# A change to a kernel

A Trainium2 kernel in Tile for eight cores. Each change is traced through the code before it is run; then its result is given, and at the end why.

## The reference

~~~python
import numpy as np
import jax
import jax.numpy as jnp
def _softmax(x, axis=-1):
    return jax.nn.softmax(x, axis=axis)
def _gelu(x):
    return jax.nn.gelu(x, approximate=True)
def _silu(x):
    return jax.nn.silu(x)
def _sigmoid(x):
    return jax.nn.sigmoid(x)
def _layernorm(x, axis=-1, eps=1e-05):
    m = jnp.mean(x, axis=axis, keepdims=True)
    v = jnp.var(x, axis=axis, keepdims=True)
    return (x - m) / jnp.sqrt(v + eps)
def _scatter_add(tgt, idx, src, axis=0):
    return tgt.at[idx].add(src)
def _segment_sum(src, seg, n):
    return jax.ops.segment_sum(src, seg, n)
kernel_name = 'mk_sandwich_d1_jaxref_r8_9cdc19'
def setup_float32(seed: int=0):
    np.random.seed(seed)
    _w = jnp.asarray
    def _L0_attn_setup():
        import jax, jax.numpy as jnp
        import numpy as np
        EPS = 1e-08
        def rms_norm(x, scale):
            d = x.shape[-1]
            norm = jnp.linalg.norm(x, ord=2, axis=-1, keepdims=True)
            rms = norm * d ** (-0.5)
            return scale * (x / (rms + EPS))
        key = jax.random.key(0)
        ks = jax.random.split(key, 4)
        B, N, C, H = (2, 256, 128, 16)
        hd = C // H
        x = jax.random.normal(ks[0], (B, N, C), dtype=jnp.float32)
        Wqkv = jax.random.normal(ks[1], (C, 3 * C), dtype=jnp.float32) * C ** (-0.5)
        Wproj = jax.random.normal(ks[2], (C, C), dtype=jnp.float32) * C ** (-0.5)
        bproj = jnp.zeros((C,), dtype=jnp.float32)
        q_scale = jnp.ones((hd,), dtype=jnp.float32)
        k_scale = jnp.ones((hd,), dtype=jnp.float32)
        return {'x': x, 'Wqkv': Wqkv, 'Wproj': Wproj, 'bproj': bproj, 'q_scale': q_scale, 'k_scale': k_scale}
    _L0_attn_in = _L0_attn_setup()
    def _L0_ffn_setup():
        import jax, jax.numpy as jnp
        import numpy as np
        E, K = (8, 2)
        DM, DE = (128, 352)
        B, S = (1, 256)
        EPS = 1e-06
        def _rmsnorm(x, w):
            var = jnp.mean(jnp.square(x), axis=-1, keepdims=True)
            return x * jax.lax.rsqrt(var + EPS) * w
        key = jax.random.key(0)
        kx, kg, k1, k2, k3 = jax.random.split(key, 5)
        def kaiming_uniform(k, shape, fan_in):
            bound = 1.0 / np.sqrt(fan_in)
            return jax.random.uniform(k, shape, jnp.float32, -bound, bound)
        return {'x': jax.random.normal(kx, (B, S, DM), jnp.float32), 'gate_w': kaiming_uniform(kg, (E, DM), DM), 'rms_w': jnp.ones((DM,), jnp.float32), 'W1': kaiming_uniform(k1, (E, DE, DM), DE * DM), 'W2': kaiming_uniform(k2, (E, DE, DM), DE * DM), 'W3': kaiming_uniform(k3, (E, DM, DE), DM * DE)}
    _L0_ffn_in = _L0_ffn_setup()
    _d = {'L0_attn_x': _L0_attn_in['x'], 'L0_attn_Wqkv': _L0_attn_in['Wqkv'], 'L0_attn_Wproj': _L0_attn_in['Wproj'], 'L0_attn_bproj': _L0_attn_in['bproj'], 'L0_attn_q_scale': _L0_attn_in['q_scale'], 'L0_attn_k_scale': _L0_attn_in['k_scale'], 'L0_ffn_gate_w': _L0_ffn_in['gate_w'], 'L0_ffn_rms_w': _L0_ffn_in['rms_w'], 'L0_ffn_W1': _L0_ffn_in['W1'], 'L0_ffn_W2': _L0_ffn_in['W2'], 'L0_ffn_W3': _L0_ffn_in['W3']}
    _x0 = _d['L0_attn_x']
    _d['L0_attn_x'] = jax.random.normal(jax.random.fold_in(jax.random.key(0), 1), (4, 512, 128), dtype=_x0.dtype)
    del _x0
    return _d
def reference_float32(L0_attn_x, L0_attn_Wqkv, L0_attn_Wproj, L0_attn_bproj, L0_attn_q_scale, L0_attn_k_scale, L0_ffn_gate_w, L0_ffn_rms_w, L0_ffn_W1, L0_ffn_W2, L0_ffn_W3):
    def _L0_attn_ref(x, Wqkv, Wproj, bproj, q_scale, k_scale):
        import jax, jax.numpy as jnp
        import numpy as np
        EPS = 1e-08
        def rms_norm(x, scale):
            d = x.shape[-1]
            norm = jnp.linalg.norm(x, ord=2, axis=-1, keepdims=True)
            rms = norm * d ** (-0.5)
            return scale * (x / (rms + EPS))
        B, N, C = x.shape
        H = 16
        hd = C // H
        scale = hd ** (-0.5)
        qkv = (x @ Wqkv).reshape(B, N, 3, H, hd)
        qkv = jnp.transpose(qkv, (2, 0, 3, 1, 4))
        q, k, v = (qkv[0], qkv[1], qkv[2])
        q = rms_norm(q, q_scale)
        k = rms_norm(k, k_scale)
        attn = jnp.einsum('bhnc,bhmc->bhnm', q, k) * scale
        attn = jax.nn.softmax(attn, axis=-1)
        out = jnp.einsum('bhnm,bhmc->bhnc', attn, v)
        out = jnp.transpose(out, (0, 2, 1, 3)).reshape(B, N, C)
        return out @ Wproj + bproj
    def _L0_ffn_ref(x, gate_w, rms_w, W1, W2, W3):
        import jax, jax.numpy as jnp
        import numpy as np
        E, K = (8, 2)
        DM, DE = (128, 352)
        B, S = (1, 256)
        EPS = 1e-06
        def _rmsnorm(x, w):
            var = jnp.mean(jnp.square(x), axis=-1, keepdims=True)
            return x * jax.lax.rsqrt(var + EPS) * w
        y = _rmsnorm(x, rms_w)
        logits = jnp.einsum('bsd,ed->bse', y, gate_w)
        vals, idx = jax.lax.top_k(logits, K)
        w = jax.nn.softmax(vals, axis=-1)
        w_full = jnp.einsum('bsk,bske->bse', w, jax.nn.one_hot(idx, E, dtype=x.dtype))
        up = jnp.einsum('bsd,end->bsen', y, W1)
        gate = jnp.einsum('bsd,end->bsen', y, W2)
        h = jax.nn.silu(up) * gate
        out = jnp.einsum('bsen,emn->bsem', h, W3)
        comb = jnp.einsum('bsem,bse->bsm', out, w_full)
        return x + comb
    x = L0_attn_x
    x = x + _layernorm(_L0_attn_ref(_layernorm(x, axis=-1), L0_attn_Wqkv, L0_attn_Wproj, L0_attn_bproj, L0_attn_q_scale, L0_attn_k_scale), axis=-1)
    x = x + _layernorm(_L0_ffn_ref(_layernorm(x, axis=-1), L0_ffn_gate_w, L0_ffn_rms_w, L0_ffn_W1, L0_ffn_W2, L0_ffn_W3), axis=-1)
    return x
_drawn_inputs = setup_float32
def setup_float32(seed=0):
    import zlib
    import numpy as np
    out = dict(_drawn_inputs(seed))
    spreads = {'L0_attn_bproj': (0.0, 0.1),
     'L0_attn_q_scale': (1.0, 0.2),
     'L0_attn_k_scale': (1.0, 0.2),
     'L0_ffn_rms_w': (1.0, 0.6)}
    factors = {'L0_ffn_gate_w': 47.621, 'L0_ffn_W1': 44.297, 'L0_ffn_W2': 43.579, 'L0_ffn_W3': 43.438}
    for name, (base, spread) in spreads.items():
        noise = np.random.default_rng([zlib.crc32(name.encode()), seed]).standard_normal(out[name].shape)
        drawn = base * np.exp(spread * noise) if base else spread * noise
        out[name] = jnp.asarray(drawn.astype(out[name].dtype))
    for name, factor in factors.items():
        out[name] = (out[name] * factor).astype(out[name].dtype)
    return out
def setup_inputs():
    return {k: jnp.asarray(v).astype(jnp.bfloat16) for k, v in setup_float32(0).items()}
def reference(**inputs):
    out = reference_float32(**{k: v.astype(jnp.float32) for k, v in inputs.items()})
    return jax.tree.map(lambda v: v.astype(jnp.bfloat16), out)
~~~

## The kernel

This version passes the check below.

~~~python
from contextlib import ExitStack
import concourse.bass as bass
import concourse.tile as tile
from concourse import mybir
from concourse.libnrt import ArmIdentity
from concourse.replica_groups import get_dma_mask_from_physical
F32 = mybir.dt.float32
BF = mybir.dt.bfloat16
I32 = mybir.dt.int32
ACT = mybir.ActivationFunctionType
OP = mybir.AluOpType
AX = mybir.AxisListType
ALL = [list(range(8))]
H, HD, C, DE, E = 16, 8, 128, 352, 8
WF = 1152
LIMIT = 20.0
ORDER = """
exp:8 S:10@6 pv:7 exp:9 S:11@2 rec:0 at:0 pv:8@4 tr:0@5 exp:10 S:12@0 aT:0 pb0:0@5 proj:0 pv:9 exp:11 bn:0 S:13@6 aggr:0 u:0 pv:10 ttr:0 exp:12 n1:0
vps:0 S:14@2 pv:11 a:0 exp:13 v2:0 S:15@0 z:0 n2:0 zf:0 pv:12 exp:14 res:0 pv:13 spin:1@7 dg:0 py:0@5 recl:1 x1:0 atl:1 exp:15 yT:0 pv:14 spin:2@7 pl:0@2 up:0:1@3 xf:0
max:0 up:0:2@5 tab wb:0 d:0 pv:15 wa:0 up:0:3@0 rec:1 up:0:4@2 at:1 up:0:5@1 tr:1@4 pb0:1@6 tanh:0 up:0:0@7 silu:0:1 aT:1 w:0 proj:1 silu:0:0 bc:0:1@4
ttr:1 bc:0:0@3 sqa:1 yw:0:1 silu:0:2 n1:1 vps:1 yw:0:0 silu:0:5 gate:0:5@4 gate:0:4@5 silu:0:4 a:1 gate:0:3@7 v2:1 gate:0:1@3 hh:0:5:v gcp:0:4
gate:0:0@1 n2:1 gate:0:2@2 z:1 gcp:0:0 res:1 out:0:5@5 dg:1 hh:0:4:v silu:0:3 py:1@4 hh:0:0:p yT:1 out:0:4 gcp:0:1 zf:1 pl:1@4 up:1:3@0 gcp:0:3 max:1
up:1:0@1 d:1 wb:1 up:1:2@3 xf:1 tanh:1 wa:1 silu:1:0 up:1:4@6 hh:0:1:v up:1:5@4 w:1 silu:1:4 hh:0:3:p out:0:0 hh:0:2:v bc:1:0@1 silu:1:5 bc:1:1@7
yw:1:0 out:0:1 silu:1:2 out:0:2 x1:1 out:0:3 yw:1:1 silu:1:3 gate:1:0@2 gate:1:2@3 f:0 gcp:1:0 gate:1:3@4 hh:1:2:v gate:1:4@5 ss:0:s up:1:1@0 hh:1:0:p
gcp:1:3 gate:1:5@2 hh:1:4:v gate:1:1@3 silu:1:1 out:1:2@1 hh:1:5:v out:1:4 gcp:1:1 n3:0 out:1:0 hh:1:3:v out:1:5 hh:1:1:v out:1:3 fin:0 out:1:1 f:1
ss:1:v n3:1 fin:1
"""
LATE = [False, False]
def input_shard_spec():
    r = ("core_a", "core_b", "hbm")
    return {
        "L0_attn_x": (("core_a", "core_b"), None, None),
        "L0_ffn_W1": (r, None, None),
        "L0_ffn_W2": (r, None, None),
        "L0_ffn_W3": (r, None, None),
    }
def _phys_of_rank(arm, r):
    want = arm.logical - arm.logical % 8 + r
    base = (int(arm) % 128) // 8 * 8
    for k in range(base, base + 8):
        a = ArmIdentity(k, n=128)
        if a.logical == want:
            return a.pa
    raise AssertionError("rank is not on this chip")
def kernel(tc, ins, outs):
    nc = tc.nc
    x_d = ins["L0_attn_x"]
    out_d = outs[0]
    with ExitStack() as st:
        sb = st.enter_context(tc.tile_pool(name="sb", bufs=1))
        wk = st.enter_context(tc.tile_pool(name="wk", bufs=3))
        pool_ps = st.enter_context(tc.tile_pool(name="ps", bufs=1, space=bass.MemoryType.PSUM))
        cnt = {"ps": 0, "m": 0, "s": 0}
        def ps(bank, shape, dt, name):
            cnt["ps"] += 1
            return pool_ps.tile(shape, dt, name=f"{name}_{cnt['ps']}", offset=bank * 2048)
        def ps_m(shape, dt, name):
            cnt["m"] += 1
            return ps(6 + cnt["m"] % 2, shape, dt, name)
        ET = mybir.EngineType
        man = tc.manual_schedule(engines={ET.PE, ET.DVE, ET.Activation, ET.Pool})
        man.__enter__()
        xa = sb.tile([128, 4, C], BF, name="xa")
        nc.sync.dma_start(out=xa[:].rearrange("p (g t) c -> p g (t c)", g=2), in_=x_d[0, :, :].rearrange("(g p t) c -> p g (t c)", g=2, t=2))
        qkr = sb.tile([1, 2, 8], BF, name="qkr")
        for i, n in ((0, "L0_attn_q_scale"), (1, "L0_attn_k_scale")):
            nc.sync.dma_start(out=qkr[:, i, :], in_=ins[n][:].rearrange("(o c) -> o c", o=1))
        wq = sb.tile([128, 384], BF, name="wq")
        nc.scalar.dma_start(out=wq[:, 0:256], in_=ins["L0_attn_Wqkv"][:, 0:256])
        nc.scalar.dma_start(out=wq[:, 256:384], in_=ins["L0_attn_Wqkv"][:, 256:384])
        nc.scalar.preload_act_table_set("natural_log_exp_and_others")
        half_pe = nc.tensor.partition_id() % 2
        ident = sb.tile([128, 128], BF, name="ident")
        nc.gpsimd.memset(ident[:], 0.0)
        nc.gpsimd.affine_select(out=ident[:], in_=ident[:], compare_op=OP.not_equal, fill=1.0, base=0, pattern=[[-1, 128]], channel_multiplier=1)
        blk = sb.tile([128, 16], BF, name="blk")
        nc.gpsimd.memset(blk[:], 1.0)
        nc.gpsimd.affine_select(out=blk[:], in_=blk[:], compare_op=OP.is_ge, fill=0.0, base=0, pattern=[[-8, 16]], channel_multiplier=1)
        nc.gpsimd.affine_select(out=blk[:], in_=blk[:], compare_op=OP.is_ge, fill=0.0, base=7, pattern=[[8, 16]], channel_multiplier=-1)
        mask = sb.tile([128, 16, 128], BF, name="mask")
        nc.gpsimd.tensor_copy(mask[:], blk[:].unsqueeze(2).to_broadcast([128, 16, 128]))
        kt_t = [sb.tile([128, 512], BF, name=f"kt{i}") for i in range(2)]
        nc.gpsimd.memset(kt_t[0][64:128, :], 1.0)
        nc.gpsimd.memset(kt_t[1][0:64, :], 1.0)
        va = sb.tile([128, 4, 16, 9], BF, name="va")
        nc.gpsimd.memset(va[:], 1.0)
        qm = sb.tile([128, 16, 256], BF, name="qm")
        unsafe = sb.tile([1, 1], I32, name="unsafe")
        prod = sb.tile([1, 8], F32, name="prod")
        prod2 = sb.tile([1, 8], F32, name="prod2")
        nc.gpsimd.tensor_tensor(out=prod[:], in0=qkr[:, 0, :], in1=qkr[:, 1, :], op=OP.mult)
        nc.gpsimd.tensor_tensor(out=prod2[:], in0=prod[:], in1=prod[:], op=OP.mult)
        for k in (4, 2, 1):
            nc.gpsimd.tensor_tensor(out=prod2[:, 0:k], in0=prod2[:, 0:k], in1=prod2[:, k:2 * k], op=OP.add)
        nc.gpsimd.tensor_scalar(out=unsafe[:], in0=prod2[:, 0:1], scalar1=LIMIT * LIMIT, scalar2=None, op0=OP.is_gt)
        wn = sb.tile([128, 9, 128], BF, name="wn")
        big = sb.tile([128, 2, 8, 128], BF, name="big")
        zeros = sb.tile([128, 512], BF, name="zeros")
        nc.vector.memset(zeros[:], 0.0)
        ones = sb.tile([128, 128], BF, name="ones")
        nc.vector.memset(ones[:], 1.0)
        tiny = sb.tile([128, 1], F32, name="tiny")
        nc.vector.memset(tiny[:], 1e-30)
        mhalf = sb.tile([128, 1], F32, name="mhalf")
        nc.vector.memset(mhalf[:], -0.5)
        bias = sb.tile([128, 128], BF, name="bias")
        nc.vector.memset(bias[:], 0.0)
        nc.vector.memset(qm[64:128, 0:8, :], 0.0)
        half_v = nc.vector.partition_id() % 2
        cmat = sb.tile([128, 128], BF, name="cmat")
        nc.vector.tensor_scalar(out=cmat[:], in0=ident[:], scalar1=-1.0 / 128.0, scalar2=None, op0=OP.add)
        qks = sb.tile([128, 2], BF, name="qks")
        for i, n in ((0, "L0_attn_q_scale"), (1, "L0_attn_k_scale")):
            src = ins[n][:]
            nc.sync.dma_start(out=qks[:, i:i + 1], in_=bass.AP(src.tensor, src.offset, [[0, 16], [1, 8], [1, 1]]))
        for i, n in ((0, "L0_ffn_W1"), (3, "L0_ffn_W2")):
            w = ins[n]
            nc.sync.dma_start(out=wn[:, i:i + 2, :], in_=w[0, 0:256, :].rearrange("(k p) d -> p k d", p=128))
            nc.sync.dma_start(out=wn[0:96, i + 2, :], in_=w[0, 256:352, :])
        nc.sync.dma_start(out=wn[:, 6:9, :].rearrange("p k d -> p (k d)")[:, 0:352], in_=ins["L0_ffn_W3"][0, :, :])
        wp = sb.tile([128, 128], BF, name="wp")
        nc.sync.dma_start(out=wp[:], in_=ins["L0_attn_Wproj"][:])
        rms_w = sb.tile([128, 1], BF, name="rms_w")
        nc.sync.dma_start(out=rms_w[:], in_=ins["L0_ffn_rms_w"][:].rearrange("(p o) -> p o", o=1))
        gw = sb.tile([8, 128], BF, name="gw")
        nc.sync.dma_start(out=gw[:], in_=ins["L0_ffn_gate_w"][:])
        nc.sync.dma_start(out=bias[0:1, :], in_=ins["L0_attn_bproj"][:].rearrange("(o c) -> o c", o=1))
        warm = ps(5, [128, 256], F32, "warm")
        def spin(n):
            for _ in range(n):
                nc.tensor.matmul(warm[:], lhsT=zeros[:, 0:128], rhs=zeros[:, 0:256], start=True, stop=True)
        spin(3)
        mv = sb.tile([128, 4, 2], F32, name="mv")
        bss = sb.tile([128, 4, 6], F32, name="bss")
        pxs = [ps(6 + g, [128, 256], BF, "px") for g in range(2)]
        pw = ps(4, [128, 256], F32, "pwc")
        for t in range(4):
            if t == 2:
                nc.tensor.matmul(pw[:], lhsT=cmat[:], rhs=wq[:, 0:256], start=True, stop=True)
            nc.tensor.transpose(pxs[t // 2][:, (t % 2) * 128:(t % 2) * 128 + 128], xa[:, t, :], ident[:])
        for t in range(2):
            nc.vector.bn_stats(out=bss[:, t, :], in_=xa[:, t, :])
        xT = sb.tile([128, 512], BF, name="xT")
        nc.vector.tensor_copy(xT[:, 0:256], pxs[0][:])
        nc.vector.bn_stats(out=bss[:, 2, :], in_=xa[:, 2, :])
        nc.vector.tensor_copy(xT[:, 256:512], pxs[1][:])
        wc = sb.tile([128, 384], BF, name="wc")
        nc.scalar.copy(wc[:, 0:256], pw[:])
        for t in range(3, 4):
            nc.vector.bn_stats(out=bss[:, t, :], in_=xa[:, t, :])
        for t in range(4):
            nc.vector.bn_aggr(out=mv[:, t, :], in_=bss[:, t, :])
        ve = sb.tile([128, 4], F32, name="ve")
        nc.vector.tensor_scalar(out=ve[:], in0=mv[:, :, 1], scalar1=1e-5, scalar2=None, op0=OP.add)
        spin(1)
        lq, lk = wc[:, 0:128], wc[:, 128:256]
        own = bass.ds(half_pe * 256, 256)
        pq_a = ps(0, [128, 256], F32, "pqa")
        pk_a = ps(1, [128, 256], F32, "pka")
        pq_b = ps(6, [128, 256], F32, "pqb")
        pk_b = ps(7, [128, 256], F32, "pkb")
        pv = ps(2, [128, 4, 128], F32, "pv")
        nc.tensor.matmul(pk_a[:], lhsT=lk, rhs=xT[:, 0:256], start=True, stop=True)
        nc.tensor.matmul(pq_a[:], lhsT=lq, rhs=xT[:, own], start=True, stop=True)
        pw2 = ps(3, [128, 128], F32, "pwc2")
        nc.tensor.matmul(pw2[:], lhsT=cmat[:], rhs=wq[:, 256:384], start=True, stop=True)
        nc.tensor.matmul(pk_b[:], lhsT=lk, rhs=xT[:, 0:256], start=True, stop=True)
        nc.tensor.matmul(pq_b[:], lhsT=lq, rhs=xT[:, own], start=True, stop=True)
        nc.vector.tensor_copy(wc[:, 256:384], pw2[:])
        pk2 = ps(4, [128, 256], F32, "pk2")
        nc.tensor.matmul(pk2[:], lhsT=lk, rhs=xT[:, 256:512], start=True, stop=True)
        lv = sb.tile([128, 4], F32, name="lv")
        sd = sb.tile([128, 4], F32, name="sd")
        sq = sb.tile([128, 768], BF, name="sq")
        kq = sb.tile([128, 768], BF, name="kq")
        nc.scalar.activation(sq[:, 0:256], pk_a[:], ACT.Square)
        nc.scalar.activation(sq[:, 512:768], pq_a[:], ACT.Square)
        nc.scalar.activation(lv[:], ve[:], ACT.Ln)
        nc.scalar.activation(sd[:], lv[:], ACT.Exp, scale=0.5)
        nc.vector.tensor_copy(kq[:, 0:256], pk_b[:])
        nc.vector.tensor_copy(kq[:, 512:768], pq_b[:])
        pss1 = ps(0, [128, 4, 16], F32, "pss")
        for j, b in enumerate((0, 1, 4, 5)):
            nc.tensor.matmul(pss1[:, j, :], lhsT=sq[:, b * 128:(b + 1) * 128], rhs=blk[:], start=True, stop=True)
        for t in range(4):
            nc.tensor.matmul(pv[:, t, :], lhsT=xT[:, t * 128:(t + 1) * 128], rhs=wc[:, 256:384], start=True, stop=True)
        esd = sb.tile([128, 6], F32, name="esd")
        nc.vector.tensor_scalar(out=esd[:, 0:2], in0=sd[:, 0:2], scalar1=1e-8, scalar2=None, op0=OP.mult)
        nc.vector.tensor_scalar(out=esd[:, 4:6], in0=sd[:, 2:4], scalar1=1e-8, scalar2=None, op0=OP.mult)
        nc.vector.tensor_copy(esd[:, 2:4], esd[:, bass.ds(half_v * 4, 2)])
        qs2 = sb.tile([128, 1], F32, name="qs2")
        rr = sb.tile([128, 6, 16], F32, name="rr")
        rb = sb.tile([128, 6, 16, 8], BF, name="rb")
        rstd = sb.tile([128, 4], F32, name="rstd")
        def r_exp(a, b):
            nc.scalar.activation(rb[:, a:b, :, :], rr[:, a:b, :].unsqueeze(3).to_broadcast([128, b - a, 16, 8]), ACT.Exp, scale=-1.0)
        def ssq_root(a, b, src):
            nc.scalar.activation(rr[:, a:b, :], src, ACT.Ln, scale=0.125, bias=tiny[:])
            nc.scalar.activation(rr[:, a:b, :], rr[:, a:b, :], ACT.Exp, scale=0.5)
        def add_eps(a, b, eng=nc.vector):
            eng.tensor_tensor(out=rr[:, a:b, :], in0=rr[:, a:b, :], in1=esd[:, a:b].unsqueeze(2).to_broadcast([128, b - a, 16]), op=OP.add)
        def v_scale(t):
            nc.scalar.activation(va[:, t, :, 0:8], pv[:, t, :].rearrange("p (h c) -> p h c", c=8), ACT.Copy, scale=rstd[:, t:t + 1])
        ssq_root(0, 4, pss1[:])
        nc.scalar.activation(sq[:, 256:512], pk2[:], ACT.Square)
        nc.scalar.activation(rstd[:], lv[:], ACT.Exp, scale=-0.5)
        pss2 = ps(3, [128, 2, 16], F32, "pss")
        for j in range(2):
            nc.tensor.matmul(pss2[:, j, :], lhsT=sq[:, (2 + j) * 128:(3 + j) * 128], rhs=blk[:], start=True, stop=True)
        add_eps(0, 4)
        nc.vector.tensor_copy(kq[:, 256:512], pk2[:])
        nc.vector.tensor_scalar(out=qs2[:], in0=qks[:, 0:1], scalar1=qks[:, 1:2], scalar2=8.0 ** -0.5, op0=OP.mult, op1=OP.mult)
        nc.scalar.activation(rr[:, 0:4, :], rr[:, 0:4, :], ACT.Ln)
        r_exp(2, 3)
        r_exp(0, 2)
        nc.scalar.activation(rr[:, 4:6, :], pss2[:], ACT.Ln, scale=0.125, bias=tiny[:])
        r_exp(3, 4)
        nc.scalar.activation(rr[:, 4:6, :], rr[:, 4:6, :], ACT.Exp, scale=0.5)
        add_eps(4, 6, nc.gpsimd)
        nc.gpsimd.memset(qm[0:64, 8:16, :], 0.0)
        nc.gpsimd.memset(wn[96:128, 2, :], 0.0)
        nc.gpsimd.memset(wn[96:128, 5, :], 0.0)
        nc.gpsimd.memset(wn[:, 8, 96:128], 0.0)
        nc.gpsimd.memset(big[:], 0.0)
        v_scale(0)
        v_scale(1)
        nc.scalar.activation(rr[:, 4:6, :], rr[:, 4:6, :], ACT.Ln)
        r_exp(4, 6)
        spin(4)
        unsafe_v = nc.values_load(unsafe[0:1, 0:1], engines={ET.PE, ET.DVE}, min_val=0, max_val=1,
                                  skip_runtime_bounds_check_because="is_gt writes 0 or 1")
        spin(1)
        G = {}
        qT = sb.tile([128, 256], BF, name="qT")
        pbk = ps(7, [128, 256], F32, "pbk")
        pbq = ps(6, [128, 128], F32, "pbq")
        def bcast_r(dst, b):
            nc.tensor.matmul(dst, lhsT=rb[:, b, :, :].rearrange("p h c -> p (h c)"), rhs=ident[:], start=True, stop=True)
        bcast_r(pbq[:], 2)
        bcast_r(pbk[:, 0:128], 0)
        bcast_r(pbk[:, 128:256], 1)
        def qmask(o, n, h0, nh):
            r = slice(64 * (h0 // 8), 64 * (h0 // 8) + 64)
            nc.vector.tensor_tensor(out=qm[r, h0:h0 + nh, o:o + n], in0=qT[r, o:o + n].unsqueeze(1).to_broadcast([64, nh, n]),
                                    in1=mask[r, h0:h0 + nh, 0:n], op=OP.mult)
        def kmul(lo, g, src):
            r, c = slice(64 * lo, 64 * lo + 64), slice(g * 256, g * 256 + 256)
            nc.vector.tensor_tensor(out=kt_t[lo][r, c], in0=kq[r, c], in1=src[r, :], op=OP.mult)
        def qscale(t, src):
            nc.vector.scalar_tensor_tensor(out=qT[:, t * 128:t * 128 + 128], in0=kq[:, 512 + t * 128:640 + t * 128], scalar=qs2[:],
                                           in1=src, op0=OP.mult, op1=OP.mult)
        def second_mul():
            G["pb2"] = p = ps(4, [128, 384], F32, "pb2")
            for j in range(2):
                bcast_r(p[:, j * 128:(j + 1) * 128], 4 + j)
            bcast_r(p[:, 256:384], 3)
        UN = [(hf, kt, lo) for hf in range(2) for kt, lo in ((0, 0), (1, 0), (0, 1), (1, 1), (2, 0), (3, 0), (2, 1), (3, 1))]
        oacc, s_t, pr_t = {}, {}, {}
        def s_mm(u, bank=None):
            hf, kt, lo = UN[u]
            s = ps((0, 6, 2)[u % 3] if bank is None else bank, [128, 1024], F32, "s")
            s_t[u] = s
            for j in range(2):
                h0 = 8 * lo + 4 * j
                nc.tensor.matmul(s[:, j * 512:j * 512 + 512], lhsT=kt_t[lo][:, kt * 128:(kt + 1) * 128],
                                 rhs=qm[:, h0:h0 + 4, hf * 128:hf * 128 + 128], start=True, stop=True)
        def s_mm0():
            s_t[0] = [ps(j, [128, 512], F32, "s0") for j in range(2)]
            for j in range(2):
                nc.tensor.matmul(s_t[0][j][:], lhsT=kt_t[0][:, 0:128], rhs=qm[:, 4 * j:4 * j + 4, 0:128], start=True, stop=True)
        def s_exp0():
            pr_t[0] = pr = wk.tile([128, 8, 128], BF, tag="pr", name="pr")
            for j in range(2):
                nc.scalar.activation(pr[:, 4 * j:4 * j + 4, :].rearrange("p h q -> p (h q)"), s_t[0][j][:], ACT.Exp)
        def s_exp(u):
            pr = wk.tile([128, 8, 128], BF, tag="pr", name="pr")
            pr_t[u] = pr
            nc.scalar.activation(pr[:].rearrange("p h q -> p (h q)"), s_t[u][:], ACT.Exp)
        def pv_mm(u, bank=5):
            hf, kt, lo = UN[u]
            if u % 8 == 0:
                o = ps(bank, [128, 16, 9], F32, "o")
                oacc[hf] = o
                nc.tensor.matmul(o[:].rearrange("p h c -> p (h c)"), lhsT=zeros[:, 0:128], rhs=zeros[:, 0:144], start=True, stop=False, skip_group_check=True)
            o = oacc[hf]
            for i in range(8):
                h = 8 * lo + i
                nc.tensor.matmul(o[:, h, :], lhsT=pr_t[u][:, i, :], rhs=va[:, kt, h, :], start=False, stop=(u % 8 == 7), skip_group_check=True)
        def inv_sqrt(out, u):
            nc.gpsimd.tensor_tensor(out=out, in0=u, in1=mhalf[:], op=OP.pow)
        NQ = 1.0 + 1e-6
        def own_tokens():
            xo = sb.tile([128, 2, C], BF, name="xo")
            nc.vector.tensor_copy(xo[:], xa[:, bass.ds(half_v * 2, 2), :])
            mo = sb.tile([128, 2, 2], F32, name="mo")
            nc.vector.tensor_copy(mo[:], mv[:, bass.ds(half_v * 2, 2), :])
            vx = sb.tile([128, 2], F32, name="vx")
            nc.gpsimd.tensor_scalar(out=vx[:], in0=mo[:, :, 1], scalar1=NQ, scalar2=1e-11, op0=OP.mult, op1=OP.add)
            xc = sb.tile([128, 2, C], F32, name="xc")
            for t in range(2):
                nc.gpsimd.tensor_scalar(out=xc[:, t, :], in0=xo[:, t, :], scalar1=mo[:, t, 0:1], scalar2=None, op0=OP.subtract)
            G.update(mo=mo, vx=vx, xc=xc)
        T = {}
        def new(n, h, shape, dt=F32):
            T[n, h] = t = sb.tile(shape, dt, name=f"{n}_{h}")
            return t
        def o_rec_part(h, a, b):
            if ("rec", h) not in T:
                new("rec", h, [128, 16])
                new("at", h, [128, 16, 8], BF)
            nc.vector.reciprocal(T["rec", h][:, a:b], oacc[h][:, a:b, 8])
        def o_at_part(h, a, b):
            nc.vector.tensor_tensor(out=T["at", h][:, a:b, :], in0=oacc[h][:, a:b, 0:8], in1=T["rec", h][:, a:b].unsqueeze(2).to_broadcast([128, b - a, 8]), op=OP.mult)
        def o_recl(h):
            o_rec_part(h, 0, 8)
        def o_atl(h):
            o_at_part(h, 0, 8)
        def o_rec(h):
            o_rec_part(h, 8 if h else 0, 16)
        def o_at(h):
            o_at_part(h, 8 if h else 0, 16)
        def o_tr(h, bank):
            T["pa", h] = t = ps(bank, [128, 128], BF, "pa")
            nc.tensor.transpose(t[:], T["at", h][:].rearrange("p h c -> p (h c)"), ident[:])
        def o_aT(h):
            nc.vector.tensor_copy(new("aT", h, [128, 128], BF)[:], T["pa", h][:])
        def o_pb0(h, bank):
            T["pq", h] = t = ps(bank, [128, 130], F32, "pp")
            T["pp", h] = t[:, 0:128]
            nc.tensor.matmul(t[:], lhsT=ones[:], rhs=biasc[:], start=True, stop=False, skip_group_check=True)
        def o_proj(h):
            nc.tensor.matmul(T["pp", h], lhsT=T["aT", h][:], rhs=wpc[:], start=False, stop=True, skip_group_check=True)
        def o_sqa(h):
            nc.scalar.activation(new("sqd", h, [128, 130])[:], T["pq", h][:], ACT.Square, scale=128.0 ** -0.5, accum_out=new("n1", h, [128, 1])[:])
        def o_bn(h):
            nc.vector.bn_stats(out=new("bs", h, [128, 6])[:], in_=T["pp", h])
        def o_ttr(h):
            nc.vector.tensor_tensor_reduce(out=new("dmp", h, [128, 128])[:], in0=T["pp", h], in1=G["xc"][:, h, :], scale=2.0 * NQ / 128.0, scalar=0.0,
                                           op0=OP.mult, op1=OP.add, accum_out=new("c2", h, [128, 1])[:])
        def o_aggr(h):
            nc.vector.bn_aggr(out=new("m1", h, [128, 2])[:], in_=T["bs", h][:])
        def o_u(h):
            nc.vector.tensor_scalar(out=new("n1", h, [128, 1])[:], in0=T["m1", h][:, 1:2], scalar1=1e-5, scalar2=None, op0=OP.add)
        def o_vps(h):
            nc.vector.tensor_scalar(out=new("vps", h, [128, 1])[:], in0=T["n1", h][:], scalar1=-1e-5, scalar2=NQ, op0=OP.add, op1=OP.mult)
        def o_n1(h):
            inv_sqrt(new("n1r", h, [128, 1])[:], T["n1", h][:])
        def o_n2(h):
            inv_sqrt(new("n2r", h, [128, 1])[:], T["n2", h][:])
        def o_a(h):
            nc.vector.scalar_tensor_tensor(out=new("a", h, [128, 1])[:], in0=T["vps", h][:], scalar=T["n1r", h][:], in1=T["c2", h][:], op0=OP.mult, op1=OP.add)
        def o_z(h):
            nc.vector.scalar_tensor_tensor(out=new("z", h, [128, 128], BF)[:], in0=T["pp", h], scalar=T["n1r", h][:], in1=G["xc"][:, h, :], op0=OP.mult, op1=OP.add)
        def o_v2(h):
            nc.vector.scalar_tensor_tensor(out=new("n2", h, [128, 1])[:], in0=T["a", h][:], scalar=T["n1r", h][:], in1=G["vx"][:, h:h + 1], op0=OP.mult, op1=OP.add)
        def o_zf(h):
            nc.vector.scalar_tensor_tensor(out=new("zf", h, [128, 128])[:], in0=T["pp", h], scalar=T["n1r", h][:], in1=G["xc"][:, h, :], op0=OP.mult, op1=OP.add)
        def o_dg(h):
            nc.vector.tensor_scalar(out=new("dg", h, [128, 128], BF)[:], in0=ident[:], scalar1=T["n2r", h][:], scalar2=None, op0=OP.mult)
        def o_res(h):
            uc = new("uc", h, [128, 1])
            nc.gpsimd.tensor_scalar(out=uc[:], in0=T["n2", h][:], scalar1=1.0 / NQ, scalar2=1e-5, op0=OP.mult, op1=OP.add)
            inv_sqrt(new("r2", h, [128, 1])[:], uc[:])
        def o_xf(h):
            nc.gpsimd.tensor_scalar(out=new("xf", h, [128, 128])[:], in0=T["zf", h][:], scalar1=T["r2", h][:], scalar2=None, op0=OP.mult)
        def o_x1(h):
            nc.gpsimd.tensor_scalar(out=new("x1", h, [128, 128])[:], in0=T["zf", h][:], scalar1=G["mo"][:, h, 0:1], scalar2=None, op0=OP.add)
        def o_py(h, bank):
            T["py", h] = t = ps(bank, [128, 128], F32, "py")
            nc.tensor.matmul(t[:], lhsT=T["z", h][:], rhs=T["dg", h][:], start=True, stop=True)
        def o_yT(h):
            nc.vector.tensor_scalar(out=new("yT", h, [128, 128], BF)[:], in0=T["py", h][:], scalar1=rmsf[:], scalar2=None, op0=OP.mult)
        def o_pl(h, bank):
            T["pl", h] = t = ps(bank, [128, 8], F32, "pl")
            nc.tensor.matmul(t[:], lhsT=T["yT", h][:], rhs=gT[:], start=True, stop=True)
        def o_max(h):
            nc.vector.max(out=new("t8", h, [128, 8])[:], in_=T["pl", h][:])
        def o_d(h):
            t8 = T["t8", h]
            nc.vector.tensor_tensor(out=new("d", h, [128, 1])[:], in0=t8[:, 0:1], in1=t8[:, 1:2], op=OP.subtract)
        def o_wb(h):
            nc.vector.tensor_scalar(out=new("wb", h, [128, 8])[:], in0=T["pl", h][:], scalar1=T["t8", h][:, 1:2], scalar2=0.5, op0=OP.is_ge, op1=OP.mult)
        def o_wa(h):
            nc.vector.scalar_tensor_tensor(out=new("wa", h, [128, 8])[:], in0=T["pl", h][:], scalar=T["t8", h][:, 0:1], in1=T["wb", h][:], op0=OP.is_ge, op1=OP.subtract)
        def o_tab():
            nc.scalar.preload_act_table_set("silu_and_others")
        def o_tanh(h):
            nc.scalar.activation(new("th", h, [128, 1])[:], T["d", h][:], ACT.Tanh, scale=0.5)
        def o_w(h):
            w = new("w", h, [128, 8], F32 if LATE[h] else BF)
            nc.vector.scalar_tensor_tensor(out=w[:], in0=T["wa", h][:], scalar=T["th", h][:], in1=T["wb", h][:], op0=OP.mult, op1=OP.add)
            T["yw", h] = None if LATE[h] else sb.tile([128, 8, 128], BF, name=f"yw{h}")
        def o_bc(h, q, bank):
            T["pb", h, q] = t = ps(bank, [128, 4, 128], F32, "pb")
            for e in range(4):
                nc.tensor.matmul(t[:, e, :], lhsT=T["w", h][:, 4 * q + e:4 * q + e + 1].to_broadcast([128, 128]), rhs=ident[:], start=True, stop=True)
        def o_ywc(h, q):
            c = sb.tile([128, 4, 128], BF, name=f"ywc{h}{q}")
            nc.scalar.copy(c[:], T["pb", h, q][:])
            T["pb", h, q] = c
        def o_yw(h, q):
            nc.vector.tensor_tensor(out=T["yw", h][:, 4 * q:4 * q + 4, :], in0=T["pb", h, q][:], in1=T["yT", h][:].unsqueeze(1).to_broadcast([128, 4, 128]), op=OP.mult)
        def o_up(h, g, bank):
            T["up", h, g] = t = ps(bank, [128, 4, 128], F32, "up")
            for i in range(4):
                e, k = divmod(4 * g + i, 3)
                nc.tensor.matmul(t[:, i, :], lhsT=wall[:, e, k * 128:(k + 1) * 128], rhs=T["yT", h][:], start=True, stop=True)
        def o_silu(h, g):
            T["silu", h, g] = s = sb.tile([128, 4, 128], BF, name=f"silu{h}{g}")
            nc.scalar.activation(s[:], T["up", h, g][:], ACT.Silu)
        def o_gate(h, g, bank):
            T["gate", h, g] = t = ps(bank, [128, 4, 128], F32, "gate")
            for i in range(4):
                e, k = divmod(4 * g + i, 3)
                nc.tensor.matmul(t[:, i, :], lhsT=wall[:, e, 384 + k * 128:384 + (k + 1) * 128], rhs=T["yT", h][:] if LATE[h] else T["yw", h][:, e, :], start=True, stop=True)
        def o_gcp(h, g):
            c = sb.tile([128, 4, 128], BF, name=f"gcp{h}{g}")
            nc.scalar.copy(c[:], T["gate", h, g][:])
            T["gate", h, g] = c
        def o_hh(h, g, eng):
            T["hh", h, g] = t = sb.tile([128, 4, 128], BF, name=f"hh{h}{g}")
            eng.tensor_tensor(out=t[:], in0=T["silu", h, g][:], in1=T["gate", h, g][:], op=OP.mult)
        def o_out(h, g, bank):
            if bank is not None:
                T["acc", h] = ps(bank, [128, 128], F32, "acc")
            n = T.get(("nout", h), 0)
            T["nout", h] = n + 1
            for i in range(4):
                e, k = divmod(4 * g + i, 3)
                nc.tensor.matmul(T["acc", h][:], lhsT=T["hh", h, g][:, i, :], rhs=wall[:, e, 768 + k * 128:768 + (k + 1) * 128], start=(n == 0 and i == 0), stop=(n == 5 and i == 3))
        def o_oute(h, e, bank):
            q = e // 4
            if bank is not None:
                T["accq", h, q] = ps(bank, [128, 4, 128], F32, "accq")
            for k in range(3):
                g, i = divmod(3 * e + k, 4)
                nc.tensor.matmul(T["accq", h, q][:, e % 4, :], lhsT=T["hh", h, g][:, i, :], rhs=wall[:, e, 768 + k * 128:768 + (k + 1) * 128], start=(k == 0), stop=(k == 2))
        def o_stt(h, e):
            src = T["f", h] if e else T["xf", h]
            f = new("f", h, [128, 128]) if e == 0 else T["f", h]
            nc.vector.scalar_tensor_tensor(out=f[:], in0=T["accq", h, e // 4][:, e % 4, :], scalar=T["w", h][:, e:e + 1], in1=src[:], op0=OP.mult, op1=OP.add)
        def o_f(h):
            if not LATE[h]:
                nc.vector.tensor_tensor(out=new("f", h, [128, 128])[:], in0=T["acc", h][:], in1=T["xf", h][:], op=OP.add)
        def o_ss(h, eng):
            f, u = T["f", h], new("n3", h, [128, 1])
            dmp = new("dmp3", h, [128, 128])
            if eng is nc.scalar:
                nc.scalar.activation(dmp[:], f[:], ACT.Square, scale=128.0 ** -0.5, accum_out=u[:])
            else:
                nc.vector.tensor_tensor_reduce(out=dmp[:], in0=f[:], in1=f[:], scale=1.0 / 128.0, scalar=1e-5, op0=OP.mult, op1=OP.add, accum_out=u[:])
        def o_n3(h):
            u = T["n3", h]
            if h == 0:
                u = new("n3p", h, [128, 1])
                nc.gpsimd.tensor_scalar(out=u[:], in0=T["n3", h][:], scalar1=1e-5, scalar2=None, op0=OP.add)
            inv_sqrt(new("n3r", h, [128, 1])[:], u[:])
        def o_fin(h):
            nc.vector.scalar_tensor_tensor(out=new("fin", h, [128, 128], BF)[:], in0=T["f", h][:], scalar=T["n3r", h][:], in1=T["x1", h][:], op0=OP.mult, op1=OP.add)
        PLAIN = {"rec": o_rec, "recl": o_recl, "atl": o_atl, "pb0": o_pb0, "sqa": o_sqa, "at": o_at, "tr": o_tr, "aT": o_aT, "proj": o_proj, "bn": o_bn, "ttr": o_ttr, "aggr": o_aggr, "u": o_u, "vps": o_vps, "a": o_a, "z": o_z,
                 "v2": o_v2, "n1": o_n1, "n2": o_n2, "zf": o_zf, "dg": o_dg, "res": o_res, "xf": o_xf, "x1": o_x1, "py": o_py, "yT": o_yT, "pl": o_pl, "max": o_max, "d": o_d, "wb": o_wb,
                 "wa": o_wa, "tab": o_tab, "tanh": o_tanh, "w": o_w, "bc": o_bc, "ywc": o_ywc, "yw": o_yw, "up": o_up, "silu": o_silu, "gate": o_gate, "gcp": o_gcp,
                 "stt": o_stt, "f": o_f, "n3": o_n3, "fin": o_fin}
        def run(text):
            for item in text.split():
                item, _, bank = item.partition("@")
                n, *a = item.split(":")
                a = [int(v) for v in a if v.isdigit()] + [v for v in a if not v.isdigit()]
                bank = int(bank) if bank else None
                if n == "exp":
                    s_exp(a[0])
                elif n == "S":
                    s_mm(a[0], bank)
                elif n == "pv":
                    pv_mm(a[0], bank)
                elif n == "spin":
                    t = ps(bank, [128, 256], F32, "spin")
                    for _ in range(a[0]):
                        nc.tensor.matmul(t[:], lhsT=zeros[:, 0:128], rhs=zeros[:, 0:256], start=True, stop=True)
                elif n == "hh":
                    o_hh(a[0], a[1], {"p": nc.gpsimd, "v": nc.vector}[a[2]])
                elif n == "ss":
                    o_ss(a[0], {"s": nc.scalar, "v": nc.vector}[a[1]])
                elif n == "out":
                    o_out(a[0], a[1], bank)
                elif n == "oute":
                    o_oute(a[0], a[1], bank)
                elif bank is not None:
                    PLAIN[n](*a, bank)
                else:
                    PLAIN[n](*a)
        out_v = out_d.rearrange("b n c -> (b n) c").rearrange("(r p t) c -> t p r c", r=8, t=2)
        def gather(hf, fin):
            for arm in tc.SwitchCoreId([mybir.EngineType.Pool], n=128):
                rank = arm.logical % 8
                root = _phys_of_rank(arm, 0)
                if rank:
                    cc.remote_dma(big[:, hf, rank, :], fin[:], remote_sem=cc.sems[1 + hf], pid=root.pnc, routing_id=root.rid,
                                  dma_engine_mask=get_dma_mask_from_physical(arm.pa.phys, root.phys))
                else:
                    tot = sum(bin(get_dma_mask_from_physical(_phys_of_rank(arm, r).phys, root.phys)).count("1") for r in range(1, 8))
                    cc.wait_inc(cc.sems[1 + hf], tot, acquire=[big[:, hf, :, :]])
            nc.sync.dma_start(out=out_v[hf, :, 0, :], in_=fin[:])
            nc.sync.dma_start(out=out_v[hf, :, 1:8, :], in_=big[:, hf, 1:8, :])
        wmine = sb.tile([128, WF], BF, name="wmine")
        wall = sb.tile([128, 8, WF], BF, name="wall")
        def w_prep(a, b):
            dt = BF if b <= 6 else F32
            pT = ps(4, [128, 512], dt, "pT")
            for k in range(a, b):
                d = pT[:, (k - a) * 128:(k - a + 1) * 128]
                if k < 6:
                    nc.tensor.transpose(d, wn[:, k, :], ident[:])
                else:
                    nc.tensor.matmul(d, lhsT=wn[:, k, :], rhs=cmat[:], start=True, stop=True)
            nc.vector.tensor_copy(wmine[:, a * 128:b * 128], pT[:, 0:(b - a) * 128])
        rmsf = sb.tile([128, 1], F32, name="rmsf")
        gT = sb.tile([128, 8], BF, name="gT")
        wpc = sb.tile([128, 128], BF, name="wpc")
        biasc = sb.tile([128, 130], BF, name="biasc")
        nc.gpsimd.memset(biasc[:, 128:130], 0.0)
        nc.gpsimd.memset(biasc[0:1, 128:129], 0.03564453125)
        nc.gpsimd.memset(biasc[0:1, 129:130], 0.0030784606933594)
        def centre_proj():
            for i, (src, dst) in enumerate(((wp, wpc[:]), (bias, biasc[:, 0:128]))):
                bs = sb.tile([128, 6], F32, name=f"bsw{i}")
                ma = sb.tile([128, 2], F32, name=f"maw{i}")
                nc.vector.bn_stats(out=bs[:], in_=src[:])
                nc.vector.bn_aggr(out=ma[:], in_=bs[:])
                nc.vector.tensor_scalar(out=dst, in0=src[:], scalar1=ma[:, 0:1], scalar2=None, op0=OP.subtract)
        def small_w():
            nc.vector.tensor_copy(rmsf[:], rms_w[:])
            pg_ = ps(4, [128, 8], BF, "pgT")
            nc.tensor.transpose(pg_[:], gw[:], ident[0:8, 0:8])
            nc.vector.tensor_copy(gT[:], pg_[:])
        def early2():
            for b in (2, 3):
                bcast_r(pbk[:, b * 128:(b + 1) * 128], b)
        def send_w():
            nonlocal cc
            cc = st.enter_context(tc.collective(replica_groups=ALL, shared_outs=[wall[:], big[:]], sems=3))
            inc = cc.remote_dma_broadcast_einops(wall[:], wmine[:], remote_sem=cc.sems[0], repeat="R p f -> S p R f")
            cc.wait_inc(cc.sems[0], inc, acquire=[wall[:]])
        cc = None
        def row_maxima():
            for j, b in enumerate((4, 5, 3)):
                bcast_r(pbx[:, j * 128:(j + 1) * 128], b)
            nc.vector.tensor_tensor(out=ktx[:, 0:256], in0=kq[:, 0:256], in1=pbk[:], op=OP.mult)
            nc.vector.tensor_tensor(out=ktx[:, 256:512], in0=kq[:, 256:512], in1=pbx[:, 0:256], op=OP.mult)
            for hf, src in ((0, pbq[:]), (1, pbx[:, 256:384])):
                nc.vector.scalar_tensor_tensor(out=qTx[:], in0=kq[:, 512 + hf * 128:640 + hf * 128], scalar=qs2[:], in1=src, op0=OP.mult, op1=OP.mult)
                for h in range(16):
                    nc.vector.tensor_tensor(out=qmx[:, h % 2, :], in0=qTx[:], in1=mask[:, h, :], op=OP.mult)
                    nc.tensor.matmul(scr[:], lhsT=qmx[:, h % 2, :], rhs=ktx[:], start=True, stop=True)
                    nc.vector.tensor_reduce(out=rmax[:, h:h + 1], in_=scr[:], op=OP.max, axis=AX.X)
                nc.vector.memset(spread[:], 0.0)
                nc.vector.tensor_scalar(out=spread[:, 64:72], in0=rmax[:, 0:8], scalar1=-1.0, scalar2=None, op0=OP.mult)
                nc.vector.tensor_scalar(out=spread[:, 0:8], in0=rmax[:, 8:16], scalar1=-1.0, scalar2=None, op0=OP.mult)
                nc.tensor.transpose(scrT[:], spread[:], ident[:])
                for r, h0, c0 in ((slice(64, 128), 0, 64), (slice(0, 64), 8, 0)):
                    nc.vector.tensor_tensor(out=qm[r, h0:h0 + 8, hf * 128:hf * 128 + 128], in0=scrT[r, :].unsqueeze(1).to_broadcast([64, 8, 128]),
                                            in1=ident[r, c0:c0 + 8].unsqueeze(2).to_broadcast([64, 8, 128]), op=OP.mult)
        scr = ps(0, [128, 512], F32, "scr")
        pbx = ps(1, [128, 384], F32, "pbx")
        scrT = ps(3, [128, 128], BF, "scrT")
        rmax = sb.tile([128, 16], F32, name="rmax")
        spread = sb.tile([128, 128], BF, name="spread")
        ktx = sb.tile([128, 512], BF, name="ktx")
        qTx = sb.tile([128, 128], BF, name="qTx")
        qmx = sb.tile([128, 2, 128], BF, name="qmx")
        with tc.If(unsafe_v != 0):
            row_maxima()
        spin(5)
        qscale(0, pbq[:])
        kmul(0, 0, pbk)
        qmask(0, 128, 0, 4)
        qmask(0, 128, 4, 4)
        kmul(1, 0, pbk)
        qmask(0, 128, 8, 4)
        qmask(0, 128, 12, 4)
        nc.vector.tensor_tensor(out=va[:, 2:4, :, 0:8], in0=pv[:, 2:4, :].rearrange("p t (h c) -> p t h c", c=8),
                                in1=rstd[:, 2:4].unsqueeze(2).unsqueeze(3).to_broadcast([128, 2, 16, 8]), op=OP.mult)
        s_mm0()
        s_mm(1)
        second_mul()
        s_mm(2)
        s_exp0()
        s_mm(3)
        kmul(0, 1, G["pb2"][:, 0:256])
        kmul(1, 1, G["pb2"][:, 0:256])
        qscale(1, G["pb2"][:, 256:384])
        pv_mm(0)
        side = {
            1: [lambda: w_prep(0, 3)],
            2: [lambda: w_prep(3, 6), lambda: qmask(128, 128, 0, 8)],
            3: [lambda: w_prep(6, 9), send_w, lambda: qmask(128, 128, 8, 8)],
            4: [small_w, own_tokens, centre_proj],
        }
        for u in range(1, 8):
            s_exp(u)
            if u < 7:
                s_mm(u + 3)
                pv_mm(u)
            for fn in side.get(u, ()):
                fn()
        run(ORDER)
        man.__exit__(None, None, None)
        gather(0, T["fin", 0])
        gather(1, T["fin", 1])
~~~

## The check

Each version is built for the chip and then run in the instruction-level simulator with its race detector on. The run must end, and the outputs must be finite and agree with the reference within bounds. A version can fail by a data race, a semaphore race, a deadlock, NaN or inf, wrong values, a read of memory that it has not written, or a refusal by the build. The simulator fills memory that was never written with NaN and refuses most reads of bytes that still belong to an earlier tile. Tile gives a tile its slot at its first write; tiles of one tag take their slots in the order in which the code first writes them, while other ready work may be reordered; a deadlock over slots is found when the kernel is built.

## Change 1, to the kernel above

~~~diff
--- before.py
+++ after.py
@@ -61,7 +61,8 @@
         man = tc.manual_schedule(engines={ET.PE, ET.DVE, ET.Activation, ET.Pool})
         man.__enter__()
         xa = sb.tile([128, 4, C], BF, name="xa")
-        nc.sync.dma_start(out=xa[:].rearrange("p (g t) c -> p g (t c)", g=2), in_=x_d[0, :, :].rearrange("(g p t) c -> p g (t c)", g=2, t=2))
+        for g in range(2):
+            nc.sync.dma_start(out=xa[:, 2 * g:2 * g + 2, :], in_=x_d[0, g * 256:g * 256 + 256, :].rearrange("(t p) c -> p t c", t=2))
         qkr = sb.tile([1, 2, 8], BF, name="qkr")
         for i, n in ((0, "L0_attn_q_scale"), (1, "L0_attn_k_scale")):
             nc.sync.dma_start(out=qkr[:, i, :], in_=ins[n][:].rearrange("(o c) -> o c", o=1))
@@ -94,7 +95,7 @@
             nc.gpsimd.tensor_tensor(out=prod2[:, 0:k], in0=prod2[:, 0:k], in1=prod2[:, k:2 * k], op=OP.add)
         nc.gpsimd.tensor_scalar(out=unsafe[:], in0=prod2[:, 0:1], scalar1=LIMIT * LIMIT, scalar2=None, op0=OP.is_gt)
         wn = sb.tile([128, 9, 128], BF, name="wn")
-        big = sb.tile([128, 2, 8, 128], BF, name="big")
+        big = nc.dram_tensor("gathered", [2, 8, 128, 128], BF)
         zeros = sb.tile([128, 512], BF, name="zeros")
         nc.vector.memset(zeros[:], 0.0)
         ones = sb.tile([128, 128], BF, name="ones")
@@ -125,6 +126,8 @@
         gw = sb.tile([8, 128], BF, name="gw")
         nc.sync.dma_start(out=gw[:], in_=ins["L0_ffn_gate_w"][:])
         nc.sync.dma_start(out=bias[0:1, :], in_=ins["L0_attn_bproj"][:].rearrange("(o c) -> o c", o=1))
+        for j in range(4):
+            nc.sync.dma_start(out=big[:].rearrange("a r p c -> (a r p c)").rearrange("(p f) -> p f", p=128)[:, 512 * j:512 * j + 512], in_=zeros[:])
         warm = ps(5, [128, 256], F32, "warm")
         def spin(n):
             for _ in range(n):
@@ -221,7 +224,6 @@
         nc.gpsimd.memset(wn[96:128, 2, :], 0.0)
         nc.gpsimd.memset(wn[96:128, 5, :], 0.0)
         nc.gpsimd.memset(wn[:, 8, 96:128], 0.0)
-        nc.gpsimd.memset(big[:], 0.0)
         v_scale(0)
         v_scale(1)
         nc.scalar.activation(rr[:, 4:6, :], rr[:, 4:6, :], ACT.Ln)
@@ -489,19 +491,19 @@
                     PLAIN[n](*a, bank)
                 else:
                     PLAIN[n](*a)
-        out_v = out_d.rearrange("b n c -> (b n) c").rearrange("(r p t) c -> t p r c", r=8, t=2)
+        out_v = out_d.rearrange("b n c -> (b n) c").rearrange("(r t p) c -> t r p c", r=8, t=2)
         def gather(hf, fin):
             for arm in tc.SwitchCoreId([mybir.EngineType.Pool], n=128):
                 rank = arm.logical % 8
                 root = _phys_of_rank(arm, 0)
                 if rank:
-                    cc.remote_dma(big[:, hf, rank, :], fin[:], remote_sem=cc.sems[1 + hf], pid=root.pnc, routing_id=root.rid,
+                    cc.remote_dma(big[hf, rank, :, :], fin[:], remote_sem=cc.sems[1 + hf], pid=root.pnc, routing_id=root.rid,
                                   dma_engine_mask=get_dma_mask_from_physical(arm.pa.phys, root.phys))
                 else:
                     tot = sum(bin(get_dma_mask_from_physical(_phys_of_rank(arm, r).phys, root.phys)).count("1") for r in range(1, 8))
-                    cc.wait_inc(cc.sems[1 + hf], tot, acquire=[big[:, hf, :, :]])
-            nc.sync.dma_start(out=out_v[hf, :, 0, :], in_=fin[:])
-            nc.sync.dma_start(out=out_v[hf, :, 1:8, :], in_=big[:, hf, 1:8, :])
+                    cc.wait_inc(cc.sems[1 + hf], tot, acquire=[big[hf, :, :, :]])
+            nc.sync.dma_start(out=out_v[hf, 0, :, :], in_=fin[:])
+            nc.sync.dma_start(out=out_v[hf, 1:8, :, :], in_=big[hf, 1:8, :, :])
         wmine = sb.tile([128, WF], BF, name="wmine")
         wall = sb.tile([128, 8, WF], BF, name="wall")
         def w_prep(a, b):
~~~

### Trace

1. The hunks, in order.
   - Hunk 1: the load of `xa` becomes two sync DMAs, and the token map changes from `(g p t)` to `(t p)` inside each 256-row group.
   - Hunk 2: `big` changes from an SBUF tile `[128, 2, 8, 128]` to a DRAM tensor `[2, 8, 128, 128]` named "gathered".
   - Hunk 3: four sync DMAs fill `big` from `zeros`.
   - Hunk 4: the Pool memset of `big` goes.
   - Hunk 5: `out_v` becomes `[t, r, p, c]`, and `remote_dma`, `wait_inc` and the output DMA that reads `big` index `big` with `hf` first. Semaphores `cc.sems[1]` and `cc.sems[2]` keep their counts.
   - `shared_outs=[wall[:], big[:]]` is unchanged in text but now names DRAM.

2. Load of `xa`. For g=0 the destination is `xa[:, 0:2, :]`, shape [128, 2, 128]. The source is rows 0..255 as `(t p) c -> p t c`, also [128, 2, 128]. For g=1 the destination is `xa[:, 2:4, :]` and the rows are 256..511. All four slots are written, and partition p of slot 2g+t holds token 256g+128t+p. The destination keeps partitions in dim 0, and its later dims step inside the partition. The last dim is a contiguous run of 128 bf16, 256 bytes, where it was 512 before. The Trainium skill's DMA page treats runs below 512 B as slower, not as wrong. The shapes agree and every element is named once.

3. Does any reader depend on the old token order? `xT` columns t*128.. come from `xa[:, t, :]`, so the key order is a permutation. `kq` and `va` use the same columns (`kt` indexes both `kt_t[lo][:, kt*128...]` and `va[:, kt, h, :]`), so the sums over keys do not change. The softmax is position-free.
   Queries are `xT[:, own]` with `own = ds(half_pe*256, 256)`, which are slots 2*half and 2*half+1. `xo` is `xa[:, ds(half_v*2, 2), :]`, the same slots, and `mo` and `esd` use that offset also. Half h therefore still owns tokens 256h..256h+255, and `hf` equals t. No other line embeds p*2+t.

4. Output map. Rank r holds batch r//2, half r%2, so its global first row is 512*(r//2)+256*(r%2) = 256r. In `out_v[t, r, p, c]` under `(r t p)`, row = 256r+128t+p. For r=0, t=0, p=0 that is row 0. For r=3, t=1, p=5 it is 768+128+5 = 901: batch 1, token 389, which is g=1, t=1, p=5 in `xa`. For r=7, t=1, p=127 it is 2047, the last row of 2048. The input and output permutations match, so the suspicion of scrambled rows is gone.

5. Zero fill. `big` has 2*8*128*128 = 262144 elements. Flattened and split with p=128 this gives 2048 per row. j=0 writes columns 0:512 and j=3 writes 1536:2048, so four pieces of [128, 512] cover it exactly and without overlap. The source `zeros` is written by `nc.vector.memset(zeros[:], 0.0)` before these lines and never rewritten. Both sides are bf16, so the sync queue does no cast. `big[:]` is rearranged first, and its columns are sliced after. No element of `big` is left unwritten, so ranks 1..7, whose copies receive nothing, still read zeros.

6. Does the fill order before the remote writes? Seven peers write rank 0's `big`, and rank 0's own four DMAs also write it. Queue order alone would not order them. The collective is opened in `send_w`, called at u=3, after the fills in the trace, and `shared_outs=[wall[:], big[:]]` names the buffer. Peers wait for a collective's ready signals, and the fill must complete before that signal. For SBUF the earlier writer was the Pool memset; now it is four DMA completions.
   Whether a plain `nc.dram_tensor` enters the same access history as a pool tile is not visible in the printed lines. The buffer is passed as an access pattern to the same argument, and nothing printed exempts DRAM. This stays the riskiest point.

7. Remote write operands. The source is `fin[:]`, [128, 128] in SBUF, and the destination is `big[hf, rank, :, :]`, [128, 128] in DRAM, 32 KiB contiguous. Rank 1 at hf=0 writes slab 1, rank 4 slab 4, rank 7 slab 7, so the slabs are disjoint. hf=1 lies 131072 elements later.
   Is HBM a legal target? The Trainium skill's page on debugging hangs counts a remote DMA into HBM as the semaphore write that ends it, so the form exists. Whether this builder asks for a special address space on the tensor is not printed.

8. Semaphore count. `tot` sums the bits of the same seven masks the senders pass as `dma_engine_mask`. The outer dim is 128 on both sides before and after. `sems[1]` serves hf=0 and `sems[2]` hf=1, so neither wait is met by the other half's increments. The count does not depend on where the data lands, and no deadlock follows from it.

9. Reads after the wait. `acquire=[big[hf, :, :, :]]` puts the Pool wait in front of the later DMA `in_=big[hf, 1:8, :, :]`. That DMA is DRAM to DRAM with shapes [7, 128, 128] on both sides. The outermost size 7 limits it to at most seven engines, which affects speed only. It reads slabs 1..7 and never slab 0, which only the fill wrote. `out_v[hf, 0, :, :]` from `fin[:]` is [128, 128] to [128, 128], and it writes 128 rows that the 1:8 DMA does not touch. On ranks 1..7 there is no wait, and the read must follow the fill. There the tracked write-then-read on "gathered" closes it, with the same reservation as step 6.

10. The removed memset. No wait was attached to it by hand. Pool neighbours `memset(wn[:, 8, 96:128], 0.0)` and `v_scale` touch other buffers. SBUF falls by 2*8*128*2 = 4096 bytes per partition, so space is not a question. The Pool order in the manual schedule loses one instruction and gains none.

11. Neighbours of the new DMAs. In code order the fills come after the `bias` load and before the output stores on the sync queue; the wait for data there is on DVE's early memset of `zeros`. Does that memset wait on anything on the queue? It has no input and is DVE's first instruction and the first write of `zeros`, so no cycle forms. `cmat` and `warm` read `ident` and `zeros`, untouched by the DMAs. The two `xa` DMAs come first on the queue and their readers follow as before.

12. Weighing. The layouts agree on both ends, the fill is complete, and the counts and slabs are unchanged. The riskiest access is the remote write into DRAM against the fill, closed by `shared_outs=[wall[:], big[:]]` if DRAM is tracked as SBUF is. If it is not, a race would be met first; a refusal of the tensor by the collective comes after that in likelihood. The forecast is a pass.

Verdict before the run: it passes the check (chance of passing: 73 in 100).

### Result

The version passed the check.

## Why change 1 passed

A near version produced NaN or inf:

~~~text
concourse.bass_interp.WorkerFailure: Worker process crashed during simulation: 2 (exit code 1), 3 (exit code 1), 4 (exit code 1), 5 (exit code 1), 6 (exit code 1), 7 (exit code 1), 8 (exit code 1)
Worker 2 raised bass_rust.NonfiniteError: gathered has 114688 nan elements, 100%
(The other workers' errors are in this exception's `raised`, and on stderr.)
~~~

From that version to this one:

~~~diff
--- before.py
+++ after.py
@@ -127,4 +127,6 @@
         nc.sync.dma_start(out=gw[:], in_=ins["L0_ffn_gate_w"][:])
         nc.sync.dma_start(out=bias[0:1, :], in_=ins["L0_attn_bproj"][:].rearrange("(o c) -> o c", o=1))
+        for j in range(4):
+            nc.sync.dma_start(out=big[:].rearrange("a r p c -> (a r p c)").rearrange("(p f) -> p f", p=128)[:, 512 * j:512 * j + 512], in_=zeros[:])
         warm = ps(5, [128, 256], F32, "warm")
         def spin(n):
~~~

The riskiest place is what ranks 1 to 7 read at the end. `nc.sync.dma_start(out=out_v[hf, 1:8, :, :], in_=big[hf, 1:8, :, :])` stands outside the switch, so every core runs it, while the peers push only into rank 0's `big`. With the Pool memset of `big` gone, only the added loop, `in_=zeros[:]` into `big[:]`, writes those bytes on the other cores.

The near version differs in that loop alone. Its message names `gathered` with 114688 NaN elements, 100%, and 7*128*128 = 114688: exactly the slice `big[hf, 1:8, :, :]` of one half. Workers 2 to 8 crashed; worker 1 is not listed, likely rank 0, whose slabs the peers fill. The rule comes from the check: memory never written holds NaN.

The fill covers it: four [128, 512] pieces make 262144 elements, all of 2*8*128*128, from `zeros`, which `nc.vector.memset(zeros[:], 0.0)` writes first. On rank 0 the read follows the peers' data through `acquire=[big[hf, :, :, :]]`; after the join it waits for the largest announced total. The changed token order cancels between the `xa` load and `out_v`.

On a chip. No chip run of this version is shown, and a pass in the simulator leaves that open.

The trace in hindsight. The forecast was right. Step 5 decided it, with step 9: the fill is what ranks 1 to 7 read.

Step 9 is false in "puts the Pool wait in front of the later DMA": the `cc.wait_inc` here, on `cc.sems[1 + hf]` and without `block_collective=True`, executes nothing; the later read of the acquired buffer itself waits for the count. Step 9 is also false in "On ranks 1..7 there is no wait": after the join the other arms are padded to the largest total. Step 10 is false in "Pool neighbours `memset(wn[:, 8, 96:128], 0.0)` and `v_scale`": `v_scale` issues `nc.scalar.activation`. Step 3 is false in "`mo` and `esd` use that offset also": `esd[:, 2:4]` is copied from `esd[:, bass.ds(half_v * 4, 2)]`, whose columns 4:6 hold the values of slots 2 and 3, so the conclusion that each half keeps its own slots stands.

Steps 6 and 7 rested on unseen builder behaviour. The pass settles, for the simulator, that the DRAM tensor is accepted and that no race of the fill with the remote writes is reported.

To carry over. When a receive buffer moves to another memory and its initialising write is removed, check on each core, including those that receive nothing, who writes every byte that the common code after the switch reads.
